# Splitting the last output group of the last sample into two row ranges, with the matmuls, the edge take and the store each done in two parts

A Trainium2 kernel in raw Bass, reviewed for correctness before it was run.

## The reference

~~~python
import numpy as np
import jax
import jax.numpy as jnp
def _softmax(x, axis=-1):
    return jax.nn.softmax(x, axis=axis)
def _gelu(x):
    return jax.nn.gelu(x, approximate=True)
def _silu(x):
    return jax.nn.silu(x)
def _sigmoid(x):
    return jax.nn.sigmoid(x)
def _layernorm(x, axis=-1, eps=1e-5):
    m = jnp.mean(x, axis=axis, keepdims=True)
    v = jnp.var(x, axis=axis, keepdims=True)
    return (x - m) / jnp.sqrt(v + eps)
def _scatter_add(tgt, idx, src, axis=0):
    return tgt.at[idx].add(src)
def _segment_sum(src, seg, n):
    return jax.ops.segment_sum(src, seg, n)
kernel_name = 'mk_conv_preact_d1_conv_nchw256_269d1e'
def setup_inputs(seed: int = 0):
    np.random.seed(seed)
    _w = jnp.asarray
    def _rec_inputs():
        import jax
        import jax.numpy as jnp
        _gk = jax.random.key(seed)
        x = -0.0003957 + 1 * jax.random.normal(jax.random.fold_in(_gk, 1), (16, 256, 56, 56), jnp.float32)
        return x
    x = _rec_inputs()
    def _L0_conv_setup():
        import jax, jax.numpy as jnp
        import numpy as np
        from jax import lax
        key = jax.random.key(seed)
        k1, k2, k3 = jax.random.split(key, 3)
        N, Cin, H, W = (16, 256, 56, 56)
        K, Cout, ks = (4, 256, 3)
        x = jax.random.normal(k1, (N, Cin, H, W), dtype=jnp.float32)
        weight = jax.random.normal(k2, (K, Cout, Cin, ks, ks), dtype=jnp.float32)
        att_w = jax.random.normal(k3, (K, Cin), dtype=jnp.float32) * 0.02
        att_b = jnp.zeros((K,), dtype=jnp.float32)
        return {'x': x, 'weight': weight, 'att_w': att_w, 'att_b': att_b}
    _L0_conv_all = _L0_conv_setup()
    _L0_conv_in = {k: v for k, v in _L0_conv_all.items() if k in ('weight', 'att_w', 'att_b', )}
    del _L0_conv_all
    return {
        "x": x,
        "L0_conv_weight": _L0_conv_in["weight"],
        "L0_conv_att_w": _L0_conv_in["att_w"],
        "L0_conv_att_b": _L0_conv_in["att_b"],
    }
def reference(x, L0_conv_weight, L0_conv_att_w, L0_conv_att_b):
    import jax
    import jax.numpy as jnp
    def _L0_conv_ref(x, weight, att_w, att_b):
        import jax, jax.numpy as jnp
        import numpy as np
        from jax import lax
        pooled = jnp.mean(x, axis=(2, 3))
        att = jax.nn.sigmoid(pooled @ att_w.T + att_b)
        agg_w = jnp.einsum('nk,kocij->nocij', att, weight)
        def conv_one(xi, wi):
            return lax.conv_general_dilated(xi[None], wi, window_strides=(1, 1), padding=[(1, 1), (1, 1)], dimension_numbers=('NCHW', 'OIHW', 'NCHW'))[0]
        out = jax.vmap(conv_one)(x, agg_w)
        return out
    def _gn(v, G=32, eps=1e-5):
        B_, C_, H_, W_ = v.shape
        g = v.reshape(B_, G, C_ // G, H_, W_)
        m = jnp.mean(g, axis=(2, 3, 4), keepdims=True)
        s = jnp.var(g, axis=(2, 3, 4), keepdims=True)
        return ((g - m) / jnp.sqrt(s + eps)).reshape(v.shape)
    def _ln_c(v, eps=1e-6):
        m = jnp.mean(v, axis=1, keepdims=True)
        s = jnp.var(v, axis=1, keepdims=True)
        return (v - m) / jnp.sqrt(s + eps)
    def _ln_t(v, eps=1e-5):
        m = jnp.mean(v, axis=-1, keepdims=True)
        s = jnp.var(v, axis=-1, keepdims=True)
        return (v - m) / jnp.sqrt(s + eps)
    def _to_tokens(v):
        B_, C_, H_, W_ = v.shape
        return v.reshape(B_, C_, H_ * W_).transpose(0, 2, 1)
    def _from_tokens(t, like):
        B_, C_, H_, W_ = like.shape
        return t.transpose(0, 2, 1).reshape(B_, C_, H_, W_)
    x = x + _L0_conv_ref(_gn(x), L0_conv_weight, L0_conv_att_w, L0_conv_att_b)
    return x
_drawn_inputs = setup_inputs
def setup_inputs(seed=0):
    import zlib
    import numpy as np
    out = dict(_drawn_inputs(seed))
    spreads = {'L0_conv_att_b': (0.0, 0.319)}
    factors = {'L0_conv_att_w': 21.764}
    for name, (base, spread) in spreads.items():
        noise = np.random.default_rng([zlib.crc32(name.encode()), seed]).standard_normal(out[name].shape)
        drawn = base * np.exp(spread * noise) if base else spread * noise
        out[name] = jnp.asarray(drawn.astype(out[name].dtype))
    for name, factor in factors.items():
        out[name] = (out[name] * factor).astype(out[name].dtype)
    return out
~~~

## The kernel before

This version passed the check below.

Parts that the change does not touch are left out, as marked.

~~~python
from contextlib import ExitStack
import concourse.bass as bass
from concourse import mybir
P = 128
N, C, H, W = 16, 256, 56, 56
K, KS = 4, 3
CT = C // P
M = 4
NC = M + KS - 1
CH = 2
CR = H // CH
TR = CR // M
U = TR * W
HP = H + 2
COLS = ((1, W), (0, W), (0, W - 1))
KX = (1, 0, 2)
GS = 8
CI = 32
JT = P // CI
TAPS = KS * P
WG = CT * KS * TAPS
EPS = 1e-5
PA, PB = 0.75, 1.5
A2, B2 = PA * PA, PB * PB
F_0, F_A, F_B = A2 * B2, 2 * A2 * (A2 - B2), 2 * B2 * (B2 - A2)
POINT = [0.0, PA, -PA, PB, -PB, None]
V_SCALE = 64.0
ATT_SCALE = 2048.0
W_TOP = 2.0 ** 14
MIX_SCALE = 2.0 ** -14
UNSCALE = 1.0 / (V_SCALE * ATT_SCALE * MIX_SCALE)
ALU = mybir.AluOpType
ACT = mybir.ActivationFunctionType
AX = mybir.AxisListType
F32 = mybir.dt.float32
F16 = mybir.dt.float16
I32 = mybir.dt.int32
ORDER = (1, 3, 2, 4, 0, 5)
SLOTS = CH * NC
GROUPS = SLOTS * CT
BANKS = 4
U_0, U_INF = F_A / F_0, F_B / PB ** 3
US = (2.0 * PA ** 3 * UNSCALE / F_A, 2.0 * UNSCALE / F_B, A2 * UNSCALE / F_A, PB * UNSCALE / F_B,
      -PA ** 3 * UNSCALE / F_A, -UNSCALE / F_B, UNSCALE / F_A, PB ** 3 * UNSCALE / F_B)
E_FIRST = [
    ("V", 0, 3), ("V", 0, 4), ("V", 0, 1), ("V", 0, 2), ("U", 0, 1), ("U", 0, 2),
    ("U", 1, 1), ("U", 1, 2), ("U", 1, 3), ("U", 1, 4), ("U", 0, 3), ("U", 0, 4),
    ("V", 1, 1), ("V", 1, 2), ("V", 0, 5), ("V", 0, 0), ("V", 1, 3), ("V", 1, 4),
    ("V", 1, 0), ("V", 1, 5),
]
E_NEXT = [
    ("V", 0, 1), ("V", 0, 2), ("V", 0, 3), ("V", 0, 4), ("U", 0, 1), ("U", 0, 2),
    ("U", 1, 1), ("U", 1, 2), ("U", 1, 3), ("U", 1, 4), ("U", 0, 3), ("U", 0, 4),
    ("V", 0, 0), ("V", 0, 5), ("V", 1, 1), ("V", 1, 2), ("V", 1, 5), ("V", 1, 3),
    ("V", 1, 4), ("V", 1, 0),
]
E_ORDER = (E_FIRST, E_NEXT)
V_LO_FIRST = [
    (0, 3), (0, 4), (0, 2), (0, 1), (0, 0), (0, 5), (1, 2), (1, 1),
    (1, 3), (1, 0), (1, 5), (1, 4),
]
V_LO_NEXT = [
    (0, 1), (0, 3), (0, 2), (0, 4), (0, 5), (0, 0), (1, 1), (1, 2),
    (1, 3), (1, 5), (1, 0), (1, 4),
]
V_LO = (V_LO_FIRST, V_LO_NEXT)
U_LO_FIRST = [
    (0, 2), (0, 1), (1, 1), (1, 2), (1, 3), (0, 3), (0, 5), (0, 0),
    (1, 4), (0, 4), (1, 5), (1, 0),
]
U_LO_NEXT = [
# ... lines 72 to 74 left out
U_LO = (U_LO_FIRST, U_LO_NEXT)
V_HI_FIRST = [
# ... lines 77 to 79 left out
V_HI_NEXT = [
# ... lines 81 to 83 left out
V_HI = (V_HI_FIRST, V_HI_NEXT)
U_HI_FIRST = [
# ... lines 86 to 88 left out
U_HI_NEXT = [
# ... lines 90 to 92 left out
U_HI = (U_HI_FIRST, U_HI_NEXT)
ACT_TAKES = [
# ... lines 95 to 97 left out
DVE_TAKES = [
    ("other", 2, 0), ("other", 3, 0), ("other", 2, 1), ("edge", 4, 0), ("other", 3, 1),
    ("edge", 4, 1), ("edge", 5, 0), ("edge", 5, 1), ("rows", 3, 0), ("rows", 3, 1),
    ("other", 8, 0), ("other", 9, 0), ("rows", 9, 0), ("other", 8, 1), ("other", 9, 1),
    ("edge", 10, 0), ("edge", 10, 1), ("edge", 11, 0), ("rows", 9, 1), ("edge", 11, 1),
]
SUMS = [(0, 0), (0, 1), (1, 0), (1, 1)]
SHIFTS = [c for chunk, c in SUMS if chunk == 0]
MAXED = [1, 4, 6]
SPLIT = ((8, 7), (6, 5), (4, 3), (2, 1), (0,))
NE, NV, NU = len(E_NEXT), len(V_LO_NEXT), len(U_LO_NEXT)
NA, ND = len(ACT_TAKES), len(DVE_TAKES)
EB = 4
PART = 512
FULL, REST = divmod(WG, PART)
assert CT == 2 and CT * REST == PART and NE % EB == 0
MIX_BANKS = 3
TAKES = CT * FULL + 1
TILE_TAKES = (FULL + 1, TAKES)
MIX_UNITS = TAKES // MIX_BANKS
SLAB = JT * PART
def conv_kernel(nc, x, w, att_w, att_b, out):
    x_dram = x.rearrange("n (c p) h w -> n p c (h w)", p=P)
    out_dram = out.rearrange("n (c p) h w -> n p c (h w)", p=P)
    with ExitStack() as ctx:
        def sb(name, shape, dt):
            return ctx.enter_context(nc.sbuf_tensor(name, shape, dt))
        def sem(name):
            return ctx.enter_context(nc.semaphore(name))
        Xs = sb("X", [P, 2 * CT * (HP - 1) + 1, W], F32)
        X = [[Xs[:, i * (HP - 1):i * (HP - 1) + HP, :] for i in range(CT * b, CT * b + CT)] for b in range(2)]
        Vs = sb("Vs", [P, NC, 2, CT, U], F16)
        Us = sb("Us", [P, NC, 2, CT, CT, KS, P], F16)
        G = sb("G", [P, CT, CT, KS, TAPS], F32)
        W32 = sb("W32", [P, TAKES, SLAB], F32)
        E = sb("E", [P, EB, CT * U], F32)
        T1 = sb("T1", [P, CT * U], F32)
        T2 = sb("T2", [P, CT * U], F32)
        TA = sb("TA", [P, CT, U], F32)
        TB = sb("TB", [P, CT, U], F32)
# ... lines 138 to 151 left out
        first_scale = small[:, 57:60]
        s1 = sb("s1", [P, CT, 2 * CH], F32)
        s2 = sb("s2", [P, CT, 2 * CH], F32)
        nk = small[:, 24:26]
        total = small[:, 26:28]
        unused = sb("unused", [P, CR * W // 2], mybir.dt.bfloat16)
        mv = sb("mv", [P, CT, 2], F32)
        mean = col[:, 0:CT]
# ... lines 160 to 178 left out
        D = sb("D", [P, 2, CI], F16)
        pM = ctx.enter_context(nc.psum_tensor("pM", [P, BANKS, 512], F32))
        pG = ctx.enter_context(nc.psum_tensor("pG", [P, MIX_BANKS, PART], F32))
        pS = ctx.enter_context(nc.psum_tensor("pS", [P, 512], F32))
        W16 = W32[:, :, :].bitcast(F16)
        w_tile = [W32[:, m, :] for m in range(TAKES)]
        w_aside = [G[:, :, :, :, :].rearrange("p c o k n -> p (c o k n)")[:, PART + SLAB * i:PART + SLAB * (i + 1)]
                   for i in range(2)]
        Us16 = Us[:, :, :, :, :, :, :].rearrange("p j s c o k n -> p (j s c o k n)").bitcast(mybir.dt.bfloat16)
        bn = unused[:, 0:CT * 8 * 6 * 2].bitcast(F32).rearrange("p (c q s) -> p c q s", c=CT, q=8)
        w_in = [sem(f"w_in{m}") for m in range(TAKES)]
        small_in = sem("small_in")
        x_in = [[sem(f"x_in{chunk}{c}") for c in range(CT)] for chunk in range(CH)]
        x_added = [[sem(f"x_added{chunk}{c}") for c in range(CT)] for chunk in range(CH)]
        x_beside = [sem(f"x_beside{c}") for c in range(CT)]
        x_summed = sem("x_summed")
        stored = [[sem(f"stored{chunk}{c}") for c in range(CT)] for chunk in range(CH)]
        pads_set = sem("pads_set")
        bias_set = sem("bias_set")
        pool_step = sem("pool_step")
        w_top = sem("w_top")
        w_all = sem("w_all")
        scale_set = sem("scale_set")
        w_hi = sem("w_hi")
        w_lo = sem("w_lo")
        w_moved = [sem(f"w_moved{i}") for i in range(2)]
        w_maxed = sem("w_maxed")
        w_summed = sem("w_summed")
        us_set = sem("us_set")
        pieces_ready = sem("pieces_ready")
        shift_ready = sem("shift_ready")
        sums_ready = sem("sums_ready")
        mean_ready = sem("mean_ready")
        logits = sem("logits")
        var_ready = sem("var_ready")
        std_ready = sem("std_ready")
        pooled_ready = sem("pooled_ready")
        exp_ready = sem("exp_ready")
        att_ready = sem("att_ready")
        normed = sem("normed")
        mixed = sem("mixed")
        taps_taken = sem("taps_taken")
        e_ready = sem("e_ready")
        v_hi = sem("v_hi")
        v_lo = sem("v_lo")
        u_hi = sem("u_hi")
        u_lo = sem("u_lo")
        group_done = sem("group_done")
        act_took = sem("act_took")
        dve_took = sem("dve_took")
        dve_step = sem("dve_step")
        def rows(b, chunk, i):
            r = CR * chunk + i
            return [X[b][c][:, r:r + M * (TR - 1) + 1:M, :] for c in range(CT)]
        def out_rows(b, chunk, o, r):
            q = CR * chunk + 1 + r
            return X[b][o][:, q:q + M * (TR - 1) + 1:M, :]
        def held(b, chunk, c):
            return X[b][c][:, 1 + CR * chunk:1 + CR * (chunk + 1), :].rearrange("p r w -> p (r w)")
        def sample(ap, n):
            return ap[n] if isinstance(n, int) else ap[bass.ds(n, 1)].rearrange("n p c m -> (n p) c m")
        def tiled(ap):
            return [ap[:, c * U:(c + 1) * U].rearrange("p (t w) -> p t w", w=W) for c in range(CT)]
        def tile_rows(ap):
            return ap.rearrange("p (t w) -> p t w", w=W)
        def v_out(j, part):
            return Vs[:, j, part, :, :].rearrange("p c m -> p (c m)")
        def v_in(j, part, c, kx):
            first, last = COLS[kx]
            return tile_rows(Vs[:, j, part, c, :])[:, :, first + kx - 1:last + kx - 1]
        def of(orders, n):
            return orders[0] if isinstance(n, int) and n == 0 else orders[1]
        def e_buf(n, it):
            return E[:, of(E_ORDER, n).index(it) % EB, :]
        def u_flat(j, part, c):
            return Us[:, j, part, c].rearrange("p o k n -> p o (k n)")
        def mix_part(ap, m):
            if m == FULL:
                return ap[:, :, FULL * PART:WG]
            c, at = (0, m) if m < FULL else (1, m - FULL - 1)
            return ap[:, c, PART * at:PART * (at + 1)]
        def halves(ap):
            return ap[:, 0:CT * TAPS].rearrange("p (o n) -> p o n", o=CT)
        def bank(k, o):
            return pM[:, CT * (k % 2) + o, 0:U]
        def count(orders, n, items):
            order = of(orders, n)
            return n * len(order) + max(order.index(item) for item in items) + 1
        def act_count(n, takes):
            return n * NA + max(ACT_TAKES.index(t) for t in takes) + 1
        LAST = ([t for t in DVE_TAKES if t[1] < NC or t[0] == "other"]
                + [("rows", 9, o) for o in range(CT)] + [("edge", k, o) for k in (10, 11) for o in range(CT)])
        assert sorted(LAST) == sorted(DVE_TAKES)
        def dve_count(n, takes):
            order = LAST if isinstance(n, int) and n == N - 1 else DVE_TAKES
            return n * ND + max(order.index(t) for t in takes) + 1
        def split_in(n):
            return SPLIT[n] if n < len(SPLIT) else ()
        def split_before(n):
            return sum((split_in(i) for i in range(n)), ())
        def is_first(n):
            return isinstance(n, int) and n == 0
        block = ctx.enter_context(nc.Block())
        @block.sync
        def _(sp):
            def load(n, b, chunk, c):
                sp.dma_start(held(b, chunk, c),
                             sample(x_dram, n)[:, c, CR * W * chunk:CR * W * (chunk + 1)]).then_inc(x_in[chunk][c], 16)
            def store(n, b, chunk, o):
                sp.dma_start(sample(out_dram, n)[:, o, CR * W * chunk:CR * W * (chunk + 1)],
                             held(b, chunk, o)).then_inc(stored[chunk][o], 16)
            def epoch(n, b, more):
                for chunk in range(CH):
                    for o in range(CT):
                        sp.wait_ge(x_added[chunk][o], n * 16 + 16)
                        store(n, b, chunk, o)
                    if more:
                        for c in range(CT):
                            sp.wait_ge(stored[chunk][c], n * 16 + 16)
                            load(n + 2, b, chunk, c)
            def last_epoch(b):
                for c in range(CT):
                    sp.wait_ge(stored[CH - 1][c], (N - 1) * 16)
                    sp.dma_start(held(1 - b, CH - 1, c),
                                 sample(x_dram, N - 1)[:, c, CR * W * (CH - 1):CR * W * CH]
                                 ).then_inc(x_beside[c], 16)
                for o in range(CT):
                    sp.wait_ge(x_added[0][o], N * 16)
                    store(N - 1, b, 0, o)
                for o in range(CT):
                    sp.wait_ge(x_summed, 3 * CT)
                    sp.wait_ge(dve_took, dve_count(N - 1, [("rows", 9, o), ("edge", 10, o), ("edge", 11, o)]))
                    store(N - 1, b, CH - 1, o)
            for chunk in range(CH):
                for c in range(CT):
                    load(0, 0, chunk, c)
            sp.dma_start(attw[:, :, :], att_w.rearrange("(c p) n -> p c n", p=P)).then_inc(small_in, 16)
            sp.dma_start(attb[:, :], att_b).then_inc(small_in, 16)
            for m in range(TAKES):
                sp.dma_start(w_tile[m], w[:, m, :]).then_inc(w_in[m], 16)
            sp.wait_ge(pieces_ready, CH * CT)
            for chunk in range(CH):
                for c in range(CT):
                    load(1, 1, chunk, c)
            with sp.Fori(0, (N - 2) // 2) as i:
                epoch(i * 2, 0, True)
                epoch(i * 2 + 1, 1, True)
            epoch(N - 2, 0, False)
            last_epoch(1)
            for chunk in range(CH):
                for c in range(CT):
                    sp.wait_ge(stored[chunk][c], N * 16)
        @block.tensor
        def _(pe):
            def logits_mm(n):
                pe.wait_ge(pooled_ready, n + 1)
                for c in range(CT):
                    mm = pe.matmul(pS[:, 2 * CT:2 * CT + 1], attw[:, c, :], pooled[:, c:c + 1],
                                   start=(c == 0), stop=(c == CT - 1))
                mm.then_inc(logits, 1)
            def mix_tile(n, m):
                if not is_first(n) or m >= MIX_BANKS:
                    pe.wait_ge(taps_taken, n * TAKES + m - MIX_BANKS + 1)
                if is_first(n):
                    pe.wait_ge(w_in[m], 16)
                elif m in split_in(n - 1):
                    pe.wait_ge(w_lo, len(split_before(n - 1)) + split_in(n - 1).index(m) + 1)
                parts = ((0, 0), (0, 1), (1, 0)) if m in split_before(n) else ((None, None),)
                for a, b in parts:
                    for j in range(JT):
                        if a is None:
                            held, moved = D32[:, :], W32[:, m, PART * j:PART * (j + 1)]
                        else:
                            held, moved = D[:, a, :], W16[:, m, SLAB * b + PART * j:SLAB * b + PART * (j + 1)]
                        mm = pe.matmul(pG[CI * j:CI * (j + 1), m % MIX_BANKS, :], held, moved, start=(not a and not b),
                                       stop=(a != 0), tile_position=(0, CI * j))
                mm.then_inc(mixed, 1)
            def mix(n, u):
                if u == 0:
                    pe.wait_ge(att_ready, n + 1)
                for m in range(MIX_BANKS * u, MIX_BANKS * (u + 1)):
                    mix_tile(n, m)
            def group(n, k, o):
                chunk, at = k // NC, k % NC
                j = ORDER[at]
                if o == 0:
                    pe.wait_ge(v_lo, count(V_LO, n, [(chunk, j)]))
                    if chunk == 0:
                        pe.wait_ge(u_lo, count(U_LO, n, [(c, j) for c in range(CT)]))
                if at < 2:
                    if chunk:
                        pe.wait_ge(dve_took, dve_count(n, [("edge", k - NC + 4, o)]))
                    elif not is_first(n):
                        pe.wait_ge(dve_took, dve_count(n - 1, [("edge", k - NC + 4 + SLOTS, o)]))
                elif at < 4:
                    pe.wait_ge(act_took, act_count(n, [(k - 2, o)]))
                else:
                    pe.wait_ge(dve_took, dve_count(n, [("other", k - 2, o)]))
                i = 0
                for c in range(CT):
                    for kx in KX:
                        first, last = COLS[kx]
                        for a, b in ((0, 0), (0, 1), (1, 0)):
                            mm = pe.matmul(tile_rows(bank(k, o))[:, :, first:last], Us[:, j, a, c, o, kx, :],
                                           v_in(j, b, c, kx), start=(at < 2 and i == 0),
                                           stop=(i == 3 * KS * CT - 1), skip_group_check=True)
                            i += 1
                mm.then_inc(group_done, 1)
            def epoch(n, more):
                group(n, 0, 0)
                group(n, 0, 1)
                group(n, 1, 0)
                group(n, 1, 1)
                group(n, 2, 0)
                group(n, 2, 1)
                group(n, 3, 0)
                group(n, 3, 1)
                group(n, 4, 0)
                group(n, 4, 1)
                group(n, 5, 0)
                group(n, 5, 1)
                group(n, 6, 0)
                group(n, 6, 1)
                if more:
                    logits_mm(n + 1)
                group(n, 7, 0)
                group(n, 7, 1)
                if more:
                    mix(n + 1, 0)
                group(n, 8, 0)
                group(n, 8, 1)
                if more:
                    mix(n + 1, 1)
                group(n, 9, 0)
                group(n, 9, 1)
                if more:
                    mix(n + 1, 2)
                group(n, 10, 0)
                group(n, 10, 1)
                group(n, 11, 0)
                group(n, 11, 1)
            def keep_clock(n):
                j = V_HI[0][0][1]
                pe.wait_ge(v_hi, 1)
                for _ in range(n):
                    pe.matmul(pS[:, P:P + TAPS], Vs[:, j, 0, 0, 0:P], Vs[:, j, 0, 0, 0:TAPS], start=True, stop=True)
            pe.wait_ge(small_in, 32)
            logits_mm(0)
            pe.wait_ge(att_ready, 1)
            mix_tile(0, 0)
            mix_tile(0, 1)
            mix_tile(0, 2)
            mix_tile(0, 3)
            mix_tile(0, 4)
            mix_tile(0, 5)
            mix_tile(0, 6)
            mix_tile(0, 7)
            mix_tile(0, 8)
            keep_clock(52)
            group(0, 0, 0)
            group(0, 0, 1)
            group(0, 1, 0)
            group(0, 1, 1)
            group(0, 2, 0)
            group(0, 2, 1)
            group(0, 3, 0)
            group(0, 3, 1)
            group(0, 4, 0)
# ... lines 447 to 468 left out
        def _(dve):
# ... lines 470 to 474 left out
            def e_free(n, it):
# ... lines 476 to 480 left out
                if kind == "V":
                    dve.wait_ge(v_lo, count(V_LO, before, [(a, j)]))
                else:
                    dve.wait_ge(u_lo, count(U_LO, before, [(a, j)]))
                return e_buf(n, it)
            def temps_free(n, it):
                at = of(E_ORDER, n).index(it)
                if not is_first(n) or at:
                    dve.wait_ge(e_ready, n * NE + at)
            def combine(dst, a, scale, d):
                for c in range(CT):
# ... lines 492 to 496 left out
            def v_single(n, b, chunk, j):
# ... lines 498 to 503 left out
                dst = tiled(e_free(n, it))
                combine(dst, rows(b, chunk, i), A2 * B2, t1).then_inc(e_ready, 1)
            def v_pair(n, b, chunk, j):
                q2 = B2 if j == 1 else A2
# ... lines 508 to 511 left out
                for m in range(2):
                    dst = e_free(n, ("V", chunk, j + m))
                    dve.scalar_tensor_tensor(out=dst, in0=T2[:, :], scalar=POINT[j + m], in1=T1[:, :],
                                             op0=ALU.mult, op1=ALU.add).then_inc(e_ready, 1)
            def u_pair(n, c, j):
                p = POINT[j]
# ... lines 518 to 522 left out
                for m in range(2):
                    dst = halves(e_free(n, ("U", c, j + m)))
                    scale, last = (p, ALU.subtract) if j + m == 4 else (POINT[j + m], ALU.add)
                    dve.scalar_tensor_tensor(out=dst, in0=G[:, c, :, 1, :], scalar=scale, in1=halves(t),
                                             op0=ALU.mult, op1=last).then_inc(e_ready, 1)
            def u_low(n, c, j):
                dve.wait_ge(u_hi, count(U_HI, n, [(c, j)]))
                if j in (0, 5):
                    src, scale = G[:, c, :, 0 if j == 0 else 2, :], U_0 if j == 0 else U_INF
# ... lines 532 to 537 left out
                dve.scalar_tensor_tensor(out=u_flat(j, 1, c), in0=src, scalar=scale, in1=u_flat(j, 0, c),
                                         op0=ALU.mult, op1=ALU.subtract).then_inc(u_lo, 1)
            def v_low(n, chunk, j):
                dve.wait_ge(v_hi, count(V_HI, n, [(chunk, j)]))
                dve.tensor_tensor(v_out(j, 1), e_buf(n, ("V", chunk, j)), v_out(j, 0),
                                  ALU.subtract).then_inc(v_lo, 1)
# ... lines 544 to 549 left out
            def first_channel_stats():
                dve.wait_ge(pieces_ready, CH * CT)
                for c in range(CT):
                    ins = dve.bn_aggr(mv[:, c, :], bn[:, c, :, :])
# ... lines 554 to 556 left out
            def channel_stats(n):
# ... lines 558 to 563 left out
                dve.scalar_tensor_tensor(out=own[:, :], in0=total[:, :], scalar=1.0 / (H * W), in1=sq[:, :],
                                         op0=ALU.mult, op1=ALU.subtract).then_inc(mean_ready, 1)
            def eights(ap):
                return ap[:, :].rearrange("p (g j) -> p g j", j=GS)
# ... lines 568 to 583 left out
            def norm_scale(n):
                dve.wait_ge(std_ready, n + 1)
                step(dve.reciprocal(rs0[:, :], std0[:, :]))
                step(dve.tensor_tensor(quo[:, :], var, rs0[:, :], ALU.mult))
                step(dve.tensor_tensor(std[:, :], quo[:, :], std0[:, :], ALU.add))
                step(dve.reciprocal(rs1[:, :], std[:, :]))
                step(dve.tensor_scalar(rstd[:, :], rs1[:, :], 2.0 * V_SCALE, None, ALU.mult))
                dve.tensor_tensor(shift[:, :], nmean, rstd[:, :], ALU.mult)
                dve.scalar_tensor_tensor(out=pooled[:, :], in0=off[:, :], scalar=2.0, in1=rs1[:, :],
                                         op0=ALU.mult, op1=ALU.mult).then_inc(pooled_ready, 1)
            def attention(n):
                dve.wait_ge(exp_ready, n + 1)
                step(dve.tensor_scalar(ex1[:, :], ex[:, :], 1.0, None, ALU.add))
                step(dve.reciprocal(att[:, :], ex1[:, :]))
                if not is_first(n):
                    dve.wait_ge(mixed, n * TAKES)
                ins = dve.tensor_scalar(D32[:, :], sel[:, :], att[:, 0:1], ATT_SCALE, ALU.mult, ALU.mult)
                whole = len(split_before(n)) < TAKES
                if not is_first(n):
                    step(ins)
                    step(dve.tensor_copy(D[:, 0, :], D32[:, :]))
                    ins = dve.tensor_tensor(D[:, 1, :], D32[:, :], D[:, 0, :], ALU.subtract)
                    if whole:
                        step(ins)
                        ins = dve.tensor_scalar(D32[:, :], D32[:, :], ws[:, 2:3], None, ALU.mult)
                ins.then_inc(att_ready, 1)
            def take_other(n, k, o):
                i = k % NC - 2
                dst = (TA, TB)[i][:, o, :]
                dve.wait_ge(act_took, act_count(n, [(k, o), (k - 2, o)]))
                dve.scalar_tensor_tensor(out=dst, in0=bank(k, o), scalar=us[:, 4 + i:5 + i], in1=dst,
                                         op0=ALU.mult, op1=ALU.add).then_inc(dve_took, 1)
            def add_rows(n, b, k, o):
                dve.wait_ge(dve_took, dve_count(n, [("other", k - 1, o), ("other", k, o)]))
                for r, src, scale in ((2, TB, B2), (1, TA, 1.0 / A2)):
                    y = out_rows(b, k // NC, o, r)
                    ins = dve.scalar_tensor_tensor(out=y, in0=tile_rows(src[:, o, :]), scalar=scale, in1=y,
                                                   op0=ALU.mult, op1=ALU.add)
                ins.then_inc(dve_took, 1)
            def take_edge(n, b, k, o):
                even = k % NC == 4
                src, col, r = (TB, 6, 0) if even else (TA, 7, M - 1)
                dve.wait_ge(dve_took, dve_count(n, [("other", k - 1 if even else k - 3, o)]))
                if k == NC - 1:
                    dve.wait_ge(e_ready, count(E_ORDER, n, [("V", 1, j) for j in range(NC)]))
                dve.wait_ge(group_done, n * GROUPS + CT * k + o + 1)
                dve.scalar_tensor_tensor(out=out_rows(b, k // NC, o, r), in0=tile_rows(bank(k, o)),
                                         scalar=us[:, col:col + 1], in1=tile_rows(src[:, o, :]),
                                         op0=ALU.mult, op1=ALU.add).then_inc(dve_took, 1)
            def add_x(b, o):
                dve.wait_ge(x_beside[o], 16)
                dve.wait_ge(dve_took, dve_count(N - 1, [("rows", 9, o)]))
                q = CR * (CH - 1) + 1
                both = [X[i][o][:, q:q + CR, :].rearrange("p (t r) w -> p t r w", r=M) for i in (b, 1 - b)]
                y, x = [half[:, :, 1:M - 1, :].rearrange("p t r w -> p t (r w)") for half in both]
                dve.tensor_tensor(y, y, x, ALU.add).then_inc(x_summed, 1)
                for src, r in ((TB, 0), (TA, M - 1)):
                    dve.tensor_tensor(tile_rows(src[:, o, :]), tile_rows(src[:, o, :]), both[1][:, :, r, :],
                                      ALU.add).then_inc(x_summed, 1)
            def last_takes(b):
                for o in range(CT):
                    add_rows(N - 1, b, 9, o)
                for o in range(CT):
                    add_x(b, o)
                dve.wait_ge(x_summed, 3 * CT)
                for k in (10, 11):
                    for o in range(CT):
                        take_edge(N - 1, b, k, o)
            def epoch(n, b, more):
                v_single(n, b, 0, 5)
                u_low(n, 1, 0)
                u_low(n, 0, 0)
                u_low(n, 0, 4)
                u_low(n, 1, 5)
                v_pair(n, b, 1, 1)
                v_low(n, 0, 5)
                v_low(n, 0, 0)
                take_other(n, 2, 0)
                v_single(n, b, 1, 5)
                u_low(n, 0, 5)
                v_low(n, 1, 1)
                take_other(n, 3, 0)
                take_other(n, 2, 1)
                v_low(n, 1, 2)
                take_edge(n, b, 4, 0)
                v_pair(n, b, 1, 3)
                take_other(n, 3, 1)
                if more:
                    channel_stats(n + 1)
                    group_shift(n + 1)
                take_edge(n, b, 4, 1)
                if more:
                    group_variance(n + 1)
                v_single(n, b, 1, 0)
                if more:
                    norm_scale(n + 1)
                v_low(n, 1, 3)
                take_edge(n, b, 5, 0)
                v_low(n, 1, 5)
                take_edge(n, b, 5, 1)
                v_low(n, 1, 0)
                add_rows(n, b, 3, 0)
                if len(split_in(n)) > 0:
                    w_low(n, 0)
                v_low(n, 1, 4)
                if more:
                    attention(n + 1)
                if len(split_in(n)) > 1:
                    w_low(n, 1)
                add_rows(n, b, 3, 1)
                if more:
                    v_pair(n + 1, 1 - b, 0, 1)
                    v_pair(n + 1, 1 - b, 0, 3)
# ... lines 697 to 701 left out
                take_other(n, 9, 0)
                if more:
                    add_rows(n, b, 9, 0)
                take_other(n, 8, 1)
                if more:
                    u_low(n + 1, 0, 1)
                    u_low(n + 1, 0, 2)
# ... lines 709 to 727 left out
            def w_max(i):
                dve.wait_ge(w_in[i], 16)
                dve.tensor_reduce(wmax[:, i:i + 1], w_tile[i], AX.X, ALU.max,
                                  apply_absolute_value=True).then_inc(w_maxed, 1)
            def norm_too(n, b, chunk, c):
                dve.wait_ge(pooled_ready, n + 1)
                y = held(b, chunk, c)
                dve.tensor_scalar(y, y, rstd[:, c:c + 1], shift[:, c:c + 1], ALU.mult, ALU.add).then_inc(normed, 1)
            def w_bound():
                if MAXED:
# ... lines 738 to 748 left out
            def unscales():
# ... lines 750 to 755 left out
                ins.then_inc(us_set, 1)
            def w_low(n, at):
                m = split_in(n)[at]
                dve.wait_ge(w_hi, len(split_before(n)) + at + 1)
                dve.scalar_tensor_tensor(out=W16[:, m, SLAB:2 * SLAB], in0=w_aside[at], scalar=ws[:, 2:3],
                                         in1=W16[:, m, 0:SLAB], op0=ALU.mult, op1=ALU.subtract).then_inc(w_lo, 1)
            dve.memset(Xs[:, 0:2 * CT * (HP - 1) + 1:HP - 1, :], 0.0).then_inc(pads_set, 1)
            dve.memset(col[:, :], 0.0).then_inc(pads_set, 1)
# ... lines 764 to 866 left out
        def _(act):
            def slot_done(n, k):
                act.wait_ge(group_done, n * GROUPS + CT * (k + 1))
            def v_high(n, chunk, j):
                at = ORDER.index(j)
                if chunk:
                    slot_done(n, at)
                elif not is_first(n):
                    slot_done(n - 1, NC + at)
                act.wait_ge(e_ready, count(E_ORDER, n, [("V", chunk, j)]))
                act.copy(v_out(j, 0), e_buf(n, ("V", chunk, j))).then_inc(v_hi, 1)
            def u_high(n, c, j):
# ... lines 879 to 883 left out
                else:
                    act.wait_ge(e_ready, count(E_ORDER, n, [("U", c, j)]))
                    src, scale = halves(e_buf(n, ("U", c, j))), 1.0
                if is_first(n):
# ... lines 888 to 891 left out
            def take_first(n, k, o):
                dst = (TA, TB)[k % NC]
                act.wait_ge(group_done, n * GROUPS + CT * k + o + 1)
                edge, at = (5, 3) if k % NC == 0 else (4, 3)
                if k >= NC:
                    act.wait_ge(dve_took, dve_count(n, [("edge", edge, o), ("rows", at, o)]))
                elif is_first(n):
                    act.wait_ge(us_set, 1)
                else:
                    act.wait_ge(dve_took, dve_count(n - 1, [("edge", NC + edge, o), ("rows", NC + at, o)]))
                act.activation(dst[:, o, :], bank(k, o), ACT.Copy,
                               scale=us[:, k % NC:k % NC + 1]).then_inc(act_took, 1)
            def take_pair(n, b, k, o):
                chunk = k // NC
                act.wait_ge(group_done, n * GROUPS + CT * k + o + 1)
                act.wait_ge(e_ready, count(E_ORDER, n, [("V", chunk, j) for j in range(NC)]))
                act.activation(out_rows(b, chunk, o, 2 if k % NC == 2 else 1), tile_rows(bank(k, o)), ACT.Copy,
                               scale=us[:, k % NC:k % NC + 1]).then_inc(act_took, 1)
            def take_taps(n, m):
                if m == 0 and not is_first(n):
                    act.wait_ge(u_lo, n * NU)
                if not is_first(n):
                    for at, first in enumerate((1, FULL)):
                        if m == first and len(split_in(n - 1)) > at:
                            act.wait_ge(w_lo, len(split_before(n - 1)) + at + 1)
                act.wait_ge(mixed, n * TAKES + m + 1)
                src = pG[:, m % MIX_BANKS, :]
# ... lines 919 to 922 left out
            def norm(n, b, chunk, c):
                act.wait_ge(pooled_ready, n + 1)
                y = X[b][c][:, 1 + CR * chunk:1 + CR * (chunk + 1), :]
                act.activation(y, y, ACT.Identity, bias=shift[:, c:c + 1], scale=rstd[:, c:c + 1]).then_inc(normed, 1)
            def sums(n, b, chunk, c):
                act.wait_ge(mean_ready, n)
                src = held(b, chunk, c)
# ... lines 930 to 956 left out
            def w_aside_too(n):
                act.wait_ge(u_lo, (n + 1) * NU)
                act.wait_ge(mixed, (n + 1) * TAKES)
                for at, m in enumerate(split_in(n)):
                    act.dma_start(w_aside[at], w_tile[m]).then_inc(w_moved[at], 16)
            def w_high(n, at):
                m = split_in(n)[at]
                act.wait_ge(w_moved[at], 16 * (1 + sum(len(split_in(i)) > at for i in range(n))))
                act.activation(W16[:, m, 0:SLAB], w_aside[at], ACT.Copy, scale=ws[:, 2:3]).then_inc(w_hi, 1)
            def bias():
                act.wait_ge(small_in, 32)
                act.mul(nattb[:, :], attb[:, :], -1.0).then_inc(bias_set, 1)
                act.wait_ge(bias_set, 1)
            def epoch(n, b, more):
                u_high(n, 0, 0)
                u_high(n, 1, 3)
# ... lines 973 to 1138 left out
        def _(pool):
            def add_input(n, b, chunk, o):
                k = NC * chunk
                pool.wait_ge(dve_took, dve_count(n, [("rows", k + 3, o), ("edge", k + 4, o), ("edge", k + 5, o)]))
                pool.dma_start(held(b, chunk, o), sample(x_dram, n)[:, o, CR * W * chunk:CR * W * (chunk + 1)],
                               accum_op=ALU.add).then_inc(x_added[chunk][o], 16)
            def epoch(n, b, chunks):
                for chunk in range(chunks):
# ... lines 1147 to 1160 left out
def kernel(x, L0_conv_weight, L0_conv_att_w, L0_conv_att_b):
# ... lines 1162 to 1176 left out
    args = [nc.dram_tensor(n, a.shape, F32, kind="ExternalInput").ap() for n, a in arrays.items()]
    args.append(nc.dram_tensor("out_dram", (N, C, H, W), F32, kind="ExternalOutput").ap())
# ... lines 1179 to 1181 left out
~~~

## The change

The tail of the kernel is serial: the last matmul group, then the last edge take, then the last store. The change cuts that group by tile rows at `TILES = (0, 5, TR)`. The first five tile rows accumulate in the usual bank, and the last two go into the idle bank 0 of `pG`. VectorE can then finish and SyncE can store the upper rows while TensorE is still computing the lower ones. The lower rows add the bank's earlier partial sum into `TA` first, and the separate `pG` sum after that.

~~~diff
--- before.py
+++ after.py
@@ -38,8 +38,9 @@
 ORDER = (1, 3, 2, 4, 0, 5)
 SLOTS = CH * NC
 GROUPS = SLOTS * CT
 BANKS = 4
+TILES = (0, 5, TR)
 U_0, U_INF = F_A / F_0, F_B / PB ** 3
 US = (2.0 * PA ** 3 * UNSCALE / F_A, 2.0 * UNSCALE / F_B, A2 * UNSCALE / F_A, PB * UNSCALE / F_B,
       -PA ** 3 * UNSCALE / F_A, -UNSCALE / F_B, UNSCALE / F_A, PB ** 3 * UNSCALE / F_B)
 E_FIRST = [
@@ -204,8 +205,10 @@
         w_moved = [sem(f"w_moved{i}") for i in range(2)]
         w_maxed = sem("w_maxed")
         w_summed = sem("w_summed")
         us_set = sem("us_set")
+        upper_done = sem("upper_done")
+        upper_rows = sem("upper_rows")
         pieces_ready = sem("pieces_ready")
         shift_ready = sem("shift_ready")
         sums_ready = sem("sums_ready")
         mean_ready = sem("mean_ready")
@@ -304,12 +307,23 @@
                                  ).then_inc(x_beside[c], 16)
                 for o in range(CT):
                     sp.wait_ge(x_added[0][o], N * 16)
                     store(N - 1, b, 0, o)
-                for o in range(CT):
-                    sp.wait_ge(x_summed, 3 * CT)
+                sp.wait_ge(x_summed, 3 * CT)
+                for o in range(CT - 1):
                     sp.wait_ge(dve_took, dve_count(N - 1, [("rows", 9, o), ("edge", 10, o), ("edge", 11, o)]))
                     store(N - 1, b, CH - 1, o)
+                o = CT - 1
+                sp.wait_ge(dve_took, dve_count(N - 1, [("rows", 9, o), ("edge", 10, o)]))
+                for part in range(2):
+                    if part:
+                        sp.wait_ge(dve_took, dve_count(N - 1, [("edge", 11, o)]))
+                    else:
+                        sp.wait_ge(upper_rows, 1)
+                    m0, m1 = (M * W * t for t in TILES[part:part + 2])
+                    at = CR * W * (CH - 1)
+                    sp.dma_start(out_dram[N - 1][:, o, at + m0:at + m1],
+                                 held(b, CH - 1, o)[:, m0:m1]).then_inc(stored[CH - 1][o], 16)
             for chunk in range(CH):
                 for c in range(CT):
                     load(0, 0, chunk, c)
             sp.dma_start(attw[:, :, :], att_w.rearrange("(c p) n -> p c n", p=P)).then_inc(small_in, 16)
@@ -326,9 +340,9 @@
             epoch(N - 2, 0, False)
             last_epoch(1)
             for chunk in range(CH):
                 for c in range(CT):
-                    sp.wait_ge(stored[chunk][c], N * 16)
+                    sp.wait_ge(stored[chunk][c], (N + (chunk == CH - 1 and c == CT - 1)) * 16)
         @block.tensor
         def _(pe):
             def logits_mm(n):
                 pe.wait_ge(pooled_ready, n + 1)
@@ -383,8 +397,23 @@
                                            v_in(j, b, c, kx), start=(at < 2 and i == 0),
                                            stop=(i == 3 * KS * CT - 1), skip_group_check=True)
                             i += 1
                 mm.then_inc(group_done, 1)
+            def last_group():
+                k, o, j = SLOTS - 1, CT - 1, ORDER[NC - 1]
+                pe.wait_ge(dve_took, dve_count(N - 1, [("other", k - 2, o)]))
+                for part in range(2):
+                    t0, t1 = TILES[part:part + 2]
+                    sums = tile_rows((bank(k, o), pG[:, 0, 0:U])[part])[:, t0:t1, :]
+                    for c in range(CT):
+                        for kx in KX:
+                            first, last = COLS[kx]
+                            for a, b in ((0, 0), (0, 1), (1, 0)):
+                                mm = pe.matmul(sums[:, :, first:last], Us[:, j, a, c, o, kx, :],
+                                               v_in(j, b, c, kx)[:, t0:t1, :],
+                                               start=(part == 1 and c == 0 and kx == KX[0] and not a and not b),
+                                               stop=(c == CT - 1 and kx == KX[-1] and a == 1), skip_group_check=True)
+                    mm.then_inc(group_done if part else upper_done, 1)
             def epoch(n, more):
                 group(n, 0, 0)
                 group(n, 0, 1)
                 group(n, 1, 0)
@@ -415,9 +444,12 @@
                     mix(n + 1, 2)
                 group(n, 10, 0)
                 group(n, 10, 1)
                 group(n, 11, 0)
-                group(n, 11, 1)
+                if more:
+                    group(n, 11, 1)
+                else:
+                    last_group()
             def keep_clock(n):
                 j = V_HI[0][0][1]
                 pe.wait_ge(v_hi, 1)
                 for _ in range(n):
@@ -639,17 +671,36 @@
                 dve.tensor_tensor(y, y, x, ALU.add).then_inc(x_summed, 1)
                 for src, r in ((TB, 0), (TA, M - 1)):
                     dve.tensor_tensor(tile_rows(src[:, o, :]), tile_rows(src[:, o, :]), both[1][:, :, r, :],
                                       ALU.add).then_inc(x_summed, 1)
+            def last_edge(b):
+                k, o = SLOTS - 1, CT - 1
+                dve.wait_ge(dve_took, dve_count(N - 1, [("other", k - 2, o)]))
+                dve.wait_ge(e_ready, count(E_ORDER, N - 1, [("V", 1, j) for j in range(NC)]))
+                dve.wait_ge(upper_done, 1)
+                for part in range(2):
+                    t0, t1 = TILES[part:part + 2]
+                    ta = tile_rows(TA[:, o, :])[:, t0:t1, :]
+                    sums = tile_rows(bank(k, o))[:, t0:t1, :]
+                    if part:
+                        step(dve.scalar_tensor_tensor(out=ta, in0=sums, scalar=us[:, 7:8], in1=ta, op0=ALU.mult,
+                                                      op1=ALU.add))
+                        sums = tile_rows(pG[:, 0, 0:U])[:, t0:t1, :]
+                        dve.wait_ge(group_done, N * GROUPS)
+                    dve.scalar_tensor_tensor(out=out_rows(b, CH - 1, o, M - 1)[:, t0:t1, :], in0=sums,
+                                             scalar=us[:, 7:8], in1=ta, op0=ALU.mult,
+                                             op1=ALU.add).then_inc(dve_took if part else upper_rows, 1)
             def last_takes(b):
                 for o in range(CT):
                     add_rows(N - 1, b, 9, o)
                 for o in range(CT):
                     add_x(b, o)
                 dve.wait_ge(x_summed, 3 * CT)
-                for k in (10, 11):
+                for k in (SLOTS - 2, SLOTS - 1):
                     for o in range(CT):
-                        take_edge(N - 1, b, k, o)
+                        if (k, o) != (SLOTS - 1, CT - 1):
+                            take_edge(N - 1, b, k, o)
+                last_edge(b)
             def epoch(n, b, more):
                 v_single(n, b, 0, 5)
                 u_low(n, 1, 0)
                 u_low(n, 0, 0)
~~~

## The check

The check is the build for the chip, then a run in the instruction-level simulator with its race detector on. The run must end, and the outputs must be finite and agree with the reference within bounds. The ways it can end:

A. it passes
B. a data race: two accesses to the same memory (SBUF, PSUM or DRAM) that nothing orders, a PSUM bank conflict among them
C. a semaphore race: a wait that different increments can meet, or an increment or clear that is not ordered with a wait and can change what the wait sees
D. deadlock or hang: instructions wait on each other for ever, whether the build finds the cycle, the simulator stops, or the run times out
E. NaN or inf turns up in an output or on the way
F. wrong values: finite, but they differ from the reference by more than the check allows
G. a read of memory that was never written or still holds another tile's data, or an access out of bounds
H. the build refuses the kernel: no space, an operand or instruction that the hardware rules do not allow, or a check of the builder such as low-precision accumulation
I. the chip stops the program with an error

## The review, before the run

Sizes: `TR` is 7, `U` is 392, `GROUPS` is 24, `ND` is 20, `TAKES` is 9. The split group is k = 11, o = 1, j = 5, in `pM` bank 3.

**Arithmetic of the split.** Before this group, bank 3 holds the sums of j = 3 and j = 4, because only `at < 2` starts a bank. Part 0 adds j = 5 to columns 0:280 with start false, as the old group did. Part 1 puts j = 5 alone into `pG[:, 0, 280:392]`. VectorE adds `us[:, 7:8]` times bank 3 columns 280:392 into `TA`, then `us[:, 7:8]` times the `pG` sum. This equals the old single take.

**Written-bits.** The only start is part 1's first matmul, with c = 0 and kx = 1. `COLS[1]` is the full width, so it writes all 112 columns that are later read. The narrower kx = 0 and kx = 2 then accumulate on set bits. The start clears only `pG` bank 0. As the Trainium skill's PSUM page says, the clear covers the 2 KiB bank of the output, so bank 3 keeps its bits.

**Reuse of `pG` bank 0 (least trusted place).** `last_group` has no wait on `taps_taken`. The last reader of that bank is ScalarE's take of tile 6 for sample N-1. The mix waits only prove takes 0 to 5: tile 8 waits for n*9+6. Take 6 fills part of `G` for c = 1, and every U value of c = 1 is built from `G`. Group chunk 0 then waits for `u_lo` of both c for every j. So take 6 precedes the U work, which precedes `u_lo`, which precedes the write. The waits inside `u_pair` and `u_high` are not shown, but without them the earlier version would already race on `G`.

**Bank conflicts.** VectorE's part 0 read of bank 3 waits on `upper_done`, and TensorE is then in `pG` bank 0. The first part 1 read is also bank 3. The `pG` read follows `dve.wait_ge(group_done, N * GROUPS)`. Before TensorE touches bank 3, it waits for take ("other", 9, 1), which itself follows ScalarE's reads of that bank.

**Semaphore counts.**
- `group_done`: part 1 supplies the single increment that the old group gave, so the total stays 384, which is the awaited value.
- `dve_took`: `LAST` ends with edges (10,0), (10,1), (11,0), (11,1). The rewritten loop skips only (11,1), and `last_edge` increments it last, to 320.
- `upper_done` and `upper_rows`: one increment each, and each is waited for at 1.
- `stored[1][1]`: 15 stores plus two give 272, and the final wait is (16+1)*16 = 272. No intermediate wait can be met by a mix of the two stores. The earlier wait at 240 runs before either is issued.

**`TA` on one engine.** The in-place update is wrapped in `step(...)` before the next instruction reads it. Part 0 reads columns 0:280, disjoint from the write to 280:392. The x addition into `TA` is covered by `x_summed` reaching 6. The wait on ("other", 9, 1) lies after (8, 1) in `LAST`, so it also covers the writer of `TA`.

**Stores.** The upper store reads elements 0:1120, which is rows 0 to 19. VectorE then still writes only rows 23 and 27. Rows 0 to 2 of each tile are covered by ("rows", 9, 1), ("edge", 10, 1) and `x_summed`; row 3 is covered by `upper_rows`. The lower store covers 1120:1568 after the last edge. The two DRAM ranges are disjoint and cover the chunk.

**Overwriting X.** `last_edge` waits on `e_ready` for every chunk 1 V value.

**Deadlock.** TensorE needs only ("other", 9, 1), which VectorE issues before `last_takes`. SyncE's waits follow VectorE's order. No cycle exists.

**Shapes.** Outputs and moving operands are both cut by `t0:t1`; widths match `COLS`. Each matmul stays inside one bank. The v_lo wait is covered by `group(n, 11, 0)` just before on the same engine.

Chances: A 93%, B 3%, C 1%, D 1%, E 0.3%, F 1%, G 0.4%, H 0.2%, I 0.1%.

Forecast: A

## The result

The version passed the check.

## An earlier try

An earlier version of this change failed with a data race:

~~~text
PsumBankConflict: PSUM bank conflict (core 0): DVE READ(pM) and the earlier PE WRITE(pM) both use PSUM bank 3, partitions 0-31, and nothing orders them: the earlier instruction is PE instruction #8542 and engine DVE is only synchronized with PE instructions through #8524. Two engines may not access one 2048-byte PSUM bank within the same 32-partition quadrant at the same time, reads included and whether or not their bytes overlap (here partitions 0-127 on PE and 0-127 on DVE): the bank is one single-ported RAM per partition and the hardware does not arbitrate. On trn2 the NEFF runs to completion and NRT reports TRAINIUM_NC_ERROR_TYPE_PSUM_COLLISION (NRT_EXEC_COMPLETED_WITH_ERR, code 1004), a colliding read can return corrupted data and a colliding Activation or DVE write is mostly dropped; measured for every pairing of a PE write, an Activation read or write and a DVE read or write in one block, clean across quadrants and across banks. Order the two with a semaphore wait, or put them on different banks. (neuron-cc's scheduler fences such pairs, in a pass concourse does not run; Tile serializes the accesses to each PSUM bank.)
[cut]
~~~

From that version to this one:

~~~diff
--- before.py
+++ after.py
@@ -397,24 +397,26 @@
                                            v_in(j, b, c, kx), start=(at < 2 and i == 0),
                                            stop=(i == 3 * KS * CT - 1), skip_group_check=True)
                             i += 1
                 mm.then_inc(group_done, 1)
             def last_group():
                 k, o, j = SLOTS - 1, CT - 1, ORDER[NC - 1]
                 pe.wait_ge(dve_took, dve_count(N - 1, [("other", k - 2, o)]))
                 for part in range(2):
                     t0, t1 = TILES[part:part + 2]
+                    sums = tile_rows((bank(k, o), pG[:, 0, 0:U])[part])[:, t0:t1, :]
                     for c in range(CT):
                         for kx in KX:
                             first, last = COLS[kx]
                             for a, b in ((0, 0), (0, 1), (1, 0)):
-                                mm = pe.matmul(tile_rows(bank(k, o))[:, t0:t1, first:last], Us[:, j, a, c, o, kx, :],
-                                               v_in(j, b, c, kx)[:, t0:t1, :], start=False,
+                                mm = pe.matmul(sums[:, :, first:last], Us[:, j, a, c, o, kx, :],
+                                               v_in(j, b, c, kx)[:, t0:t1, :],
+                                               start=(part == 1 and c == 0 and kx == KX[0] and not a and not b),
                                                stop=(c == CT - 1 and kx == KX[-1] and a == 1), skip_group_check=True)
                     mm.then_inc(group_done if part else upper_done, 1)
             def epoch(n, more):
                 group(n, 0, 0)
                 group(n, 0, 1)
                 group(n, 1, 0)
                 group(n, 1, 1)
                 group(n, 2, 0)
                 group(n, 2, 1)
@@ -668,27 +670,30 @@
                 y, x = [half[:, :, 1:M - 1, :].rearrange("p t r w -> p t (r w)") for half in both]
                 dve.tensor_tensor(y, y, x, ALU.add).then_inc(x_summed, 1)
                 for src, r in ((TB, 0), (TA, M - 1)):
                     dve.tensor_tensor(tile_rows(src[:, o, :]), tile_rows(src[:, o, :]), both[1][:, :, r, :],
                                       ALU.add).then_inc(x_summed, 1)
             def last_edge(b):
                 k, o = SLOTS - 1, CT - 1
                 dve.wait_ge(dve_took, dve_count(N - 1, [("other", k - 2, o)]))
                 dve.wait_ge(e_ready, count(E_ORDER, N - 1, [("V", 1, j) for j in range(NC)]))
+                dve.wait_ge(upper_done, 1)
                 for part in range(2):
                     t0, t1 = TILES[part:part + 2]
+                    ta = tile_rows(TA[:, o, :])[:, t0:t1, :]
+                    sums = tile_rows(bank(k, o))[:, t0:t1, :]
                     if part:
+                        step(dve.scalar_tensor_tensor(out=ta, in0=sums, scalar=us[:, 7:8], in1=ta, op0=ALU.mult,
+                                                      op1=ALU.add))
+                        sums = tile_rows(pG[:, 0, 0:U])[:, t0:t1, :]
                         dve.wait_ge(group_done, N * GROUPS)
-                    else:
-                        dve.wait_ge(upper_done, 1)
-                    dve.scalar_tensor_tensor(out=out_rows(b, CH - 1, o, M - 1)[:, t0:t1, :],
-                                             in0=tile_rows(bank(k, o))[:, t0:t1, :], scalar=us[:, 7:8],
-                                             in1=tile_rows(TA[:, o, :])[:, t0:t1, :], op0=ALU.mult,
+                    dve.scalar_tensor_tensor(out=out_rows(b, CH - 1, o, M - 1)[:, t0:t1, :], in0=sums,
+                                             scalar=us[:, 7:8], in1=ta, op0=ALU.mult,
                                              op1=ALU.add).then_inc(dve_took if part else upper_rows, 1)
             def last_takes(b):
                 for o in range(CT):
                     add_rows(N - 1, b, 9, o)
                 for o in range(CT):
                     add_x(b, o)
                 dve.wait_ge(x_summed, 3 * CT)
                 for k in (SLOTS - 2, SLOTS - 1):
                     for o in range(CT):
~~~

## Which parts matter

Each of these was run through the same check:

- the change without its part at lines 308 to 330 (from `for o in range(CT):`) of the kernel before: passed the check
- the change without its part at lines 643 to 651 (from `def last_takes(b):`) of the kernel before: deadlocked ("DeadlockException: Deadlock detected! / simulate(): machine quiescent with 5 timeline(s) still parked — deadlock: /   core 0 I-17282: parked on SemWait { wait: SyncWait { sync_type: semaphore, id: 97, ant_name: Some("barrier_Pool_Activation_PE_DVE_SP_release"), wait_mode: sem_ge_imm, wait_value: Some(1), wait_reg: None }, receive_overhead_ns: 4 }")

## Why

The change holds because the two halves of the last group no longer share a PSUM bank while two engines are at work. It also holds because each semaphore is incremented as often as its waits expect.

**Bank conflict.** The split group is k = 11, o = 1, whose `bank(k, o)` is `pM` bank 2·(11 % 2) + 1 = 3. VectorE's part 0 read starts after `dve.wait_ge(upper_done, 1)`, which proves only that part 0 of the matmuls has ended.

The earlier try had TensorE write part 1 into bank 3 as well, and the tool stopped it: "engine DVE is only synchronized with PE instructions through #8524", with the offending write at #8542. The part 1 read already waited for `group_done`, so the read in conflict was part 0's. Each part issues 2·3·3 = 18 matmuls, and 8542 − 8524 = 18. That fits the two ends of the parts, if only matmuls are numbered between them. Disjoint columns did not help, since the rule goes by bank and quadrant.

Now `(bank(k, o), pG[:, 0, 0:U])[part]` sends part 1 to another bank. VectorE reads `pG` only after `dve.wait_ge(group_done, N * GROUPS)`, and TensorE does not return to bank 3.

**Sums.** Bank 3 keeps the j = 3 and j = 4 sums, and part 0 adds j = 5 to columns 0:280 without a start. For columns 280:392 VectorE first adds the scaled old sum to `TA`, then the scaled `pG` sum, so the result is unchanged apart from fp32 rounding.

The start on part 1's first matmul matters, because `pG` bank 0 still holds mix results. By the Trainium skill's page "PSUM — Partial Sum Buffer", a write without it would add where the bits are set. Leaving that start out is not run. Nor is a start on part 0, which would discard the older sums in columns 0:280 of bank 3.

**Earlier reader of `pG` bank 0.** This is ScalarE's take of tile 6 for the last sample. By `mix_part` it fills flat elements 512:1024 of `G` for c = 1; the take's own write is in lines left out. `u_low` with c = 1, j = 5 reads `G[:, c, :, 2, :]`, which starts at 768 and overlaps that take. The groups wait for that `u_lo`. The wait between take and `u_low` lies in lines left out; the passing run reported no conflict there.

**Counts.**
- `group_done` gets one increment from part 1, as before, and reaches 16·24 = 384.
- `dve_took` gets one from part 1 and reaches 320; part 0 uses `upper_rows`. Had part 0 also used `dve_took`, the wait for ("edge", 11, 1) could pass before the lower rows were written (not run).
- `stored[1][1]` gets 15·16 + 2·16 = 272, which is the final wait.

**Parts left out.** Without the SyncE part (lines 308 to 330), the version passed. One whole store then waits for ("edge", 11, 1), so the split compute stands by itself.

Without the VectorE part (lines 643 to 651), the run deadlocked. The waiter, `sp.wait_ge(upper_rows, 1)`, stands in `last_epoch` before the last two stores. The holder is the part 0 instruction of `last_edge`, the last call in `last_takes`. It is the only increment of `upper_rows`, and with it gone SyncE waits for an instruction that does not exist. The tool line shows one timeline at the closing barrier, not SyncE's wait, which is read from the code. The hang also hides the wrong lower rows that the old take would have given.

**Not settled.** No run shows a gain in time, and the body of `step` is not shown.

## On a chip

The pass does not show that the overlap saves time on a chip, and nothing shown measures it. The in-place `TA` update relies on `step(...)`, whose body is left out. The Trainium skill's page "VectorE: DVE Perf Modes" reports stale same-engine reads on trn2 where no semaphore stands between two consecutive instructions.

## The review in hindsight

The review forecast A and was right. The deciding step was placing the two parts in physical banks: "VectorE's part 0 read of bank 3 waits on `upper_done`, and TensorE is then in `pG` bank 0." That is exactly the point on which the earlier try failed.

It also followed each count to its end: 384 for `group_done`, 320 for `dve_took`, 272 for `stored[1][1]`. It saw that part 0's increment goes to its own semaphore.

Its argument for `pG` bank 0 had one loose link. It said "every U value of c = 1 is built from `G`", which does not yet show that any awaited value needs take 6. The visible code closes this, if the take writes by `mix_part`: `PART * at` puts take 6 at 512:1024, and `u_low` with j = 5 reads from 768. The review did say openly that the waits before that read were not shown.

## What to carry to other kernels

When a PSUM result is split so that one engine reads the first piece while TensorE computes the second, give the pieces different banks. The earlier try shows that disjoint columns of one bank are still a conflict. If a piece moves to a bank that was used before, check its start flag and that bank's last reader. When one event becomes two, recount every wait, and check that each new semaphore still has its increment: leaving out the only one deadlocked the run.
